# A change to a kernel

A Trainium2 kernel in raw Bass. Each change is traced through the code before it is run; then its result is given, and at the end why.

## The inputs

From the reference program:

~~~python
kernel_name = 'mk_cond_seq_d1_seqx_r2_a1fec1'
~~~

The reference program's inputs, by name, type and shape:

~~~text
x: float32 [32, 128, 512]
cond_1024: float32 [32, 512]
mask_BxSxSx11_ik0: int32 [32, 128, 128, 11]
L0_cond_W_self: float32 [512, 1024]
L0_cond_b_self: float32 [512]
L0_cond_w_bias: float32 [11]
L0_cond_b_bias: float32 []
L0_cond_Wq: float32 [2, 512, 512]
L0_cond_bq: float32 [2, 512]
L0_cond_Wk: float32 [2, 512, 512]
L0_cond_bk: float32 [2, 512]
L0_cond_Wout: float32 [2, 16, 32, 512]
L0_cond_bout: float32 [2, 512]
~~~

## The kernel

This version passes the check below. Parts that the changes do not touch are left out, as marked.

~~~python
from contextlib import ExitStack
import numpy as np
import concourse.bass as bass
from concourse import mybir
F32 = mybir.dt.float32
F32R = mybir.dt.float32r
I32 = mybir.dt.int32
ALU = mybir.AluOpType
ACT = mybir.ActivationFunctionType
AX_X = mybir.AxisListType.X
P = 128
NEG = -9000000000000000.0
def cond_gat_kernel(nc, xkT, xrT, xT, condT, member, adj, WvO, WqqT, b_self, w_bias, b_bias, WqT, bq, WkT, bk,
                    WoT, bout, v_dram, out):
    B, _, FC, N = xT.shape
    F = FC * P
    G, _, _, GB, R = xrT.shape
    L = w_bias.shape[1]
    M = N - R
    MP, DH, D = 32, 32, 2
    HP = F // (2 * DH)
    NB = N // 32
    TOK, REST, KT = GB * N, GB * R, B * M
    KH = KT // 2
# ... lines 25 to 27 left out
    with ExitStack() as ctx:
        def sb(name, shape, dt=F32, where=ctx):
            return where.enter_context(nc.sbuf_tensor(name, shape, dt))
        def sem(name):
            return ctx.enter_context(nc.semaphore(name))
        wv_hi, wv_lo = sb("wv_hi", [P, FC, FC, P], F32R), sb("wv_lo", [P, FC, FC, P], F32R)
        kT = sb("kT", [P, HP, KT])
# ... lines 35 to 40 left out
        bself_c, bq_c, bk_c = sb("bself_c", [P, FC]), sb("bq_c", [P, HP]), sb("bk_c", [P, HP])
        wb_r, bb_r = sb("wb_r", [P, L]), sb("bb_r", [P, 1])
        x_raw = sb("x_raw", [P, 2, FC, 2 * R])
# ... lines 44 to 50 stand in the diff
        t_red = [sb(f"t_red{k}", [P, HP * NB]) for k in range(3)]
        with ExitStack() as first:
            xk_hi, xk_lo = sb("xk_hi", [P, FC, KT], F32R, first), sb("xk_lo", [P, FC, KT], F32R, first)
# ... lines 54 to 58 left out
        sf_hi, sf_lo = sb("sf_hi", [P, FC, GB, N], F32R), sb("sf_lo", [P, FC, GB, N], F32R)
        sf = [sb(f"sf{k}", [P, FC, GB, N]) for k in range(2)]
        with ExitStack() as first:
            kv_hi, kv_lo = sb("kv_hi", [P, FC, KT], F32R, first), sb("kv_lo", [P, FC, KT], F32R, first)
        qT = sb("qT", [P, HP, TOK])
        x_res = sb("x_res", [P, 2, FC, N])
# ... lines 65 to 72 stand in the diff
        SLOTS = 10
        with ExitStack() as first:
            stage = [sb(f"stage{k}", [P, F], F32, first) for k in range(SLOTS)]
        w = [sb(f"w{k}", [P, HP * NB, 32]) for k in range(2)]
        psum = ctx.enter_context(nc.psum_tensor("psum", [P, 8, 512], F32))
        bank = [psum[:, k, :] for k in range(8)]
        aff = [psum[:, 0:2, :], psum[:, 2:4, :]]
        out_ps = bank[7]
        stage_full = [sem(f"stage_full{k}") for k in range(SLOTS)]
# ... lines 82 to 90 stand in the diff
        v_zeroed, w_zeroed, w_preset = sem("v_zeroed"), sem("w_zeroed"), sem("w_preset")
        w_rounded, w_split = sem("w_rounded"), sem("w_split")
        xk_rounded, xk_split, xk_split2 = sem("xk_rounded"), sem("xk_split"), sem("xk_split2")
        xk_paired, xk_summed, kv_sums_done, kv_onehot = sem("xk_paired"), sem("xk_summed"), sem("kv_sums_done"), sem("kv_onehot")
        cond_done, cond_rounded, cond_split = sem("cond_done"), sem("cond_rounded"), sem("cond_split")
        bk_scaled = sem("bk_scaled")
        kv_mm, kv_kept, kv_rounded, kv_split = sem("kv_mm"), sem("kv_kept"), sem("kv_rounded"), sem("kv_split")
        key_mm, key_kept = sem("key_mm"), sem("key_kept")
# ... lines 99 to 105 stand in the diff
                                                                  sem("s_maxed"), sem("s_shifted"), sem("s_exped"))
        s_summed, s_inverted, w_done, wt_done = sem("s_summed"), sem("s_inverted"), sem("w_done"), sem("wt_done")
# ... lines 108 to 114 stand in the diff
            return load if load < WQQ else load - FC
        def key_unit(i):
            pair, k = divmod(i, 4)
# ... lines 118 to 122 left out
        def early_freed(u):
            if u < NKV:
                return kv_kept, u + 1
            if u < NKV + NKEY:
# ... lines 127 to 137 stand in the diff
            half, hp = divmod(o, HP)
            return hp, slice(half * TOK // 2, (half + 1) * TOK // 2)
        def main_bank(u):
            return bank[RING[MAIN.index(u) % 3]]
        def main_freed(u):
# ... lines 143 to 150 stand in the diff
        def _(sp):
            def load_weight(i):
                slot = i % SLOTS
                if i >= SLOTS:
                    old = i - SLOTS
                    if WQQ <= old < WK:
                        sp.wait_ge(cond_done, 1)
# ... lines 158 to 163 left out
                elif i < WO:
                    half, c = divmod(i - WK, FC)
# ... lines 166 to 169 left out
                else:
                    half, c = divmod(i - WQ, FC)
                    src = WqT[c * P:(c + 1) * P, half * F:(half + 1) * F]
                sp.dma_start(stage[slot][:], src).then_inc(stage_full[slot], 16)
            def load_raw(g, h):
                if g > 0:
                    sp.wait_ge(x_split, (g - 1) * 2 + h + 1)
                    sp.wait_ge(x_paired, (g - 1) * 2 + h + 1)
# ... lines 178 to 186 stand in the diff
                    sp.wait_ge(s_added, (g - 1) * GB)
                for b2 in range(2):
# ... lines 189 to 207 stand in the diff
                    sp.wait_ge(stored[b % 2], i // 2 * 16)
                sp.dma_start(x_res[:, b % 2], xT[i]).then_inc(xres_full[b % 2], 16)
            def store(g, b):
                i = g * GB + b
                sp.wait_ge(result_done, i + 1)
                sp.dma_start(out[i], x_res[:, b % 2]).then_inc(stored[b % 2], 16)
# ... lines 214 to 227 left out
            sp.dma_start(bk_c[:], bk).then_inc(small_full, 16)
            sp.dma_start(bq_c[:], bq).then_inc(small_full, 16)
            sp.dma_start(wb_r[:], w_bias.partition_broadcast(P)).then_inc(small_full, 16)
            sp.dma_start(bb_r[:], b_bias.partition_broadcast(P)).then_inc(small_full, 16)
            for i in range(WK + 2, WO):
                load_weight(i)
            load_adj(0, 0)
            load_raw(0, 0)
# ... lines 236 to 277 stand in the diff
                    load_raw(n + 2, 0)
# ... lines 279 to 292 stand in the diff
        @block.tensor
        def _(pe):
            def three_pass(ps, a_hi, a_lo, b_hi, b_lo, ready=None, close=True):
                for c in range(FC):
# ... lines 297 to 300 left out
                    mm = nc.tensor.matmul(ps, a_lo(c), b_hi(c), start=False, stop=(close and c == FC - 1))
# ... lines 302 to 338 left out
            for c in range(FC):
                pe.wait_ge(stage_full[WQQ + c], 16)
                mm = nc.tensor.matmul(bank[7], cond_sb[:, c, :], stage[WQQ + c][:], start=(c == 0), stop=(c == FC - 1))
# ... lines 342 to 353 left out
            for i in range(NKEY):
                hp, h = key_unit(i)
                cols, toks = slice(hp * P, (hp + 1) * P), slice(h * KH, (h + 1) * KH)
                if i in (0, 2):
                    pe.wait_ge(kv_split, (h + 1) * FC)
                three_pass(early(NKV + i)[:, 0:KH], lambda c: wk_hi[:, c, cols], lambda c: wk_lo[:, c, cols],
                           lambda c: kv_hi[:, c, toks], lambda c: kv_lo[:, c, toks],
                           split_of(WK + hp // FC * FC) if h == 0 and hp % FC == 0 else None).then_inc(key_mm, 1)
            for i in range(NVAL):
                d, r = divmod(i, KB)
                toks = slice(r * P, (r + 1) * P)
                three_pass(early(NKV + NKEY + i), lambda c: kv_hi[:, c, toks], lambda c: kv_lo[:, c, toks],
                           lambda c: wo_hi[d][:, c, :], lambda c: wo_lo[d][:, c, :],
                           split_of(WO + d * FC) if r == 0 else None).then_inc(val_mm, 1)
# ... lines 368 to 374 stand in the diff
                return main_bank(u)
            def sums(g):
                ps = fresh(("sum", g, 0))
                pe.wait_ge(x_summed, (g + 1) * 2)
                nc.tensor.matmul(ps[:, 0:REST], ones[:], x_sum[:], start=True, stop=True).then_inc(sums_done, 1)
            def self_features(g, o):
                ps = fresh(("self", g, o))[:, 0:REST]
                cols = slice(o * P, (o + 1) * P)
# ... lines 383 to 388 left out
                nc.tensor.matmul(ps, cvec[:, cols], onehot[:, 0:REST], start=False, stop=True).then_inc(sf_mm, 1)
            def queries(g, o):
                hp, toks = query_span(g, o)
                ps = fresh(("query", g, o))[:, 0:toks.stop - toks.start]
# ... lines 393 to 398 stand in the diff
                           split_of(WQ + o // FC * FC) if g == 0 and o % FC == 0 else None).then_inc(q_mm, 1)
            def scores(g, b):
# ... lines 401 to 451 stand in the diff
                queries(n, 0)
                queries(n, 1)
                sums(n + 1)
# ... lines 455 to 464 left out
            for o in range(4):
                queries(n, o)
            attend(g, 1)
            for o in range(4, HP + 1):
# ... lines 469 to 475 stand in the diff
            attend(g, 3)
            for o in range(HP + 4, 2 * HP):
# ... lines 478 to 484 stand in the diff
        @block.scalar
        def _(act):
            def round_weight(i):
                act.wait_ge(stage_full[i % SLOTS], (i // SLOTS + 1) * 16)
                nc.scalar.activation(weight_hi(i), stage[i % SLOTS][:], ACT.Copy).then_inc(w_rounded, 1)
            def weight_hi(i):
                if i < WQQ:
                    return wv_hi[:, i].rearrange("p c f -> p (c f)")
                if i < WO:
                    half, c = divmod(i - WK, FC)
# ... lines 495 to 497 left out
                half, c = divmod(i - WQ, FC)
# ... lines 499 to 504 left out
            def key_out(i):
                hp, h = key_unit(i)
                act.wait_ge(key_mm, i + 1)
                dst = kT[:, hp, :].rearrange("p (b m) -> p m b", m=M)[:, h * (M // 2):(h + 1) * (M // 2), :]
                nc.scalar.activation(dst, bank[early_bank(NKV + i)][:, 0:KH].rearrange("p (m b) -> p m b", b=B),
                                     ACT.Identity, bias=bk_c[:, hp:hp + 1], scale=SCALE).then_inc(key_kept, 1)
# ... lines 511 to 517 stand in the diff
                if g > 0:
                    act.wait_ge(sf_mm, g * FC)
                nc.scalar.activation(x_hi[:, :, h * 2 * R:(h + 1) * 2 * R], x_raw[:, h], ACT.Copy).then_inc(x_rounded, 1)
            def fill_kv(g):
                src = sf_kv[:].rearrange("p c (m b) -> p c b m", b=B)[:, :, g * GB:(g + 1) * GB, :]
                if g == 0:
                    act.wait_ge(val_mm, NVAL)
                else:
                    act.wait_ge(q_mm, g * HP)
                if g > 1:
                    act.wait_ge(result_done, (g - 1) * GB)
                nc.scalar.activation(sf[g % 2][:, :, :, 0:M], src, ACT.Copy).then_inc(kv_filled, 1)
                nc.scalar.activation(sf_hi[:, :, :, 0:M], src, ACT.Copy).then_inc(kv_filled, 1)
# ... lines 531 to 538 stand in the diff
                    act.wait_ge(aff_done, g * GB)
                hp, toks = query_span(g, o)
                nc.scalar.activation(qT[:, hp, toks], main_bank(("query", g, o))[:, 0:toks.stop - toks.start], ACT.Identity,
                                     bias=bq_c[:, hp:hp + 1]).then_inc(q_kept, 1)
            def exponent(g, b):
                i = g * GB + b
                act.wait_ge(s_shifted, i + 1)
                nc.scalar.activation(s[i % 3][:, :, 0:M], s[i % 3][:, :, 0:M], ACT.Exp).then_inc(s_exped, 1)
# ... lines 547 to 590 left out
            for g in range(G - 1):
# ... lines 592 to 607 left out
                query_out(n, 2)
                exponent(g, 3)
# ... lines 610 to 629 stand in the diff
        def _(dve):
            def split_weight(i):
# ... lines 632 to 635 left out
                elif i < WO:
                    half, c = divmod(i - WK, FC)
# ... lines 638 to 640 left out
                else:
                    half, c = divmod(i - WQ, FC)
# ... lines 643 to 653 left out
            def kv_keep(u):
                h, o = divmod(u, FC)
                toks = slice(h * KH, (h + 1) * KH)
                dve.wait_ge(kv_mm, u + 1)
                nc.vector.tensor_scalar(sf_kv[:, o, toks], bank[early_bank(u)][:, 0:KH], bself_c[:, o:o + 1], None, ALU.add
# ... lines 659 to 677 stand in the diff
                                               op0=ALU.add, op1=ALU.add).then_inc(comb_done, 1)
                dve.wait_ge(comb_done, i + 1)
                dve.nop().then_inc(adj_step, 1)
            def combine(g, k):
                edge_count(g, k)
                edge_weight(g, k)
                edge_bias(g, k)
            def mark(g):
                dve.wait_ge(sums_done, g + 1)
                if g > 0:
                    dve.wait_ge(sf_mm, g * FC)
                else:
                    dve.wait_ge(kv_mm, NKV)
                nc.vector.scalar_tensor_tensor(
                    out=onehot[:, 0:REST].rearrange("p (b r) -> p b r", b=GB),
                    in0=main_bank(("sum", g, 0))[:, 0:REST].rearrange("p (b r) -> p b r", b=GB), scalar=0.0,
                    in1=ind[:, g * GB:(g + 1) * GB].unsqueeze(2).broadcast_to([P, GB, R]),
# ... lines 695 to 703 stand in the diff
                if i >= 3:
                    dve.wait_ge(w_done, i - 2)
                else:
                    dve.wait_ge(w_split, LOADS - FC)
                nc.vector.transpose(s[i % 3][:].rearrange("p a m -> p (a m)"), aff[b % 2].rearrange("p a n -> p (a n)")
                                    ).then_inc(s_done, 1)
            def top(g, b):
                i = g * GB + b
                dve.wait_ge(s_added, i + 1)
                nc.vector.tensor_reduce(t_red[i % 3][:], s[i % 3][:, :, 0:M], AX_X, ALU.max).then_inc(s_maxed, 1)
            def total(g, b):
                i = g * GB + b
                dve.wait_ge(s_exped, i + 1)
                nc.vector.tensor_reduce(t_red[i % 3][:], s[i % 3][:, :, 0:M], AX_X, ALU.add).then_inc(s_summed, 1)
            def invert(g, b):
                i = g * GB + b
                dve.wait_ge(s_summed, i + 1)
                nc.vector.reciprocal(t_red[i % 3][:], t_red[i % 3][:]).then_inc(s_inverted, 1)
            def turn_weights(g, b):
                i = g * GB + b
                dve.wait_ge(w_done, i + 1)
# ... lines 725 to 738 stand in the diff
                dve.wait_ge(xres_full[b % 2], (i // 2 + 1) * 16)
                slot = x_res[:, b % 2]
                nc.vector.scalar_tensor_tensor(out=slot, in0=sf[g % 2][:, :, b, :], scalar=0.0, in1=slot, op0=ALU.max,
                                               op1=ALU.add).then_inc(result_done, 1)
# ... lines 743 to 768 left out
            combine(0, 0)
            for i in range(FC, 2 * FC):
                split_weight(WO + i)
# ... lines 772 to 783 stand in the diff
                    add_heads(g - 1, 3)
                    result(g - 1, 3)
# ... lines 786 to 790 left out
                self_low(n, 1)
                invert(g, 0)
# ... lines 793 to 800 stand in the diff
                result(g, 0)
                turn_scores(g, 3)
# ... lines 803 to 827 left out
            invert(g, 2)
            total(g, 3)
# ... lines 830 to 865 stand in the diff
        @block.gpsimd
        def _(pool):
            def x_low(g, h):
                cols = slice(h * 2 * R, (h + 1) * 2 * R)
# ... lines 870 to 872 left out
            def x_fold(g, h):
                i = g * 2 + h
                pair = x_pair[:, 0:4 * R].rearrange("p (c t) -> p c t", c=2)
                pool.wait_ge(raw_full[h], (g + 1) * 16)
                if i == 0:
                    pool.wait_ge(kv_sums_done, 2)
                else:
                    pool.wait_ge(x_summed, i)
                nc.gpsimd.tensor_tensor(pair, x_raw[:, h, 0:2], x_raw[:, h, 2:4], ALU.add).then_inc(x_paired, 1)
                pool.wait_ge(x_paired, i + 1)
                if g > 0:
# ... lines 884 to 889 stand in the diff
                pool.wait_ge(kv_rounded, u + 1)
                nc.gpsimd.tensor_tensor(kv_lo[:, o, toks], sf_kv[:, o, toks], kv_hi[:, o, toks].bitcast(F32),
                                        ALU.subtract).then_inc(kv_split, 1)
            def add_comb(g, b):
                i = g * GB + b
                pool.wait_ge(s_done, i + 1)
                if b == 0:
                    pool.wait_ge(comb_full[g % 2], (g // 2 + 1) * 8 * 16)
                view = s[i % 3][:, :, 0:M].rearrange("p (h q) m -> p h q m", h=HP)
                nc.gpsimd.tensor_tensor(
                    view, view,
                    comb[g % 2][:, b, :].rearrange("p (q m) -> p q m", q=NB).unsqueeze(1).broadcast_to([P, HP, NB, M]),
                    ALU.add).then_inc(s_added, 1)
            def shift(g, b):
                i = g * GB + b
                pool.wait_ge(s_maxed, i + 1)
                nc.gpsimd.tensor_tensor(s[i % 3][:, :, 0:M], s[i % 3][:, :, 0:M],
                                        t_red[i % 3][:].unsqueeze(2).broadcast_to([P, HP * NB, M]),
                                        ALU.subtract).then_inc(s_shifted, 1)
            def normalise(g, b):
                i = g * GB + b
                pool.wait_ge(s_inverted, i + 1)
                if i >= 2:
                    pool.wait_ge(wt_done, i - 1)
                nc.gpsimd.tensor_tensor(w[i % 2][:, :, 0:M], s[i % 3][:, :, 0:M],
                                        t_red[i % 3][:].unsqueeze(2).broadcast_to([P, HP * NB, M]),
                                        ALU.mult).then_inc(w_done, 1)
# ... lines 917 to 922 left out
            for h in range(2):
                cols = slice(h * KH, (h + 1) * KH)
# ... lines 925 to 928 left out
                nc.gpsimd.tensor_tensor(pair, xk_raw[:, 0:2, cols], xk_raw[:, 2:4, cols], ALU.add).then_inc(xk_paired, 1)
                pool.wait_ge(xk_paired, h + 1)
                nc.gpsimd.tensor_tensor(pair[:, 0], pair[:, 0], pair[:, 1], ALU.add).then_inc(xk_summed, 1)
            for u in range(NKV):
                kv_part(u)
            for h in range(2):
# ... lines 935 to 955 stand in the diff
                normalise(g, 0)
                shift(g, 1)
                if n + 1 < G:
# ... lines 959 to 969 stand in the diff
                normalise(g, 3)
# ... lines 971 to 988 stand in the diff
    import concourse.bacc as _bacc
    from concourse import mybir as _mybir
# ... lines 991 to 993 left out
    adj = _np.asarray(inputs["mask_BxSxSx11_ik0"])
# ... lines 995 to 1000 left out
    Wout, bout = _np.asarray(inputs["L0_cond_Wout"]), _np.asarray(inputs["L0_cond_bout"])
    B, N, F = x.shape
    G, GB, M = _GROUPS, B // _GROUPS, 20
    D, L = Wq.shape[0], adj.shape[-1]
    FC, HP = F // 128, F // 64
    xT = x.reshape(B, N, FC, 128).transpose(0, 3, 2, 1)
    xk = x[:, :M].transpose(1, 0, 2).reshape(2, M // 2 * B, FC, 128).transpose(0, 3, 2, 1)
# ... lines 1008 to 1013 stand in the diff
    def pair_columns(a):
        return a.reshape(D, HP, 2, 32, F).transpose(4, 1, 2, 0, 3).reshape(F, D * F)
    member = _np.zeros((128, B), _np.float32)
    for _i in range(B):
        member[_i, _i] = member[B + _i, _i] = 1.0
# ... lines 1019 to 1032 stand in the diff
    arrays, args = {}, []
    for name, a in named.items():
# ... lines 1035 to 1041 stand in the diff
    return _np.ascontiguousarray(r.results[0]["out_dram"].transpose(0, 3, 2, 1)).reshape(B, N, F)
~~~

## The check

Each version is built for the chip and then run in the instruction-level simulator with its race detector on. The run must end, and the outputs must be finite and agree with the reference within bounds. A version can fail by a data race, a semaphore race, a deadlock, NaN or inf, wrong values, a read of memory that it has not written, or a refusal by the build. The simulator fills memory that was never written with NaN and refuses most reads of bytes that still belong to an earlier tile. The race detector takes semaphore waits and drains, with what follows from them, as order. Queue order serves between TensorE's matmuls and transposes, except in the row-tile case below; on another engine it does not order a compute instruction's write after an earlier compute instruction's read, whatever the distance. It also counts as data races, when nothing orders them, two engines on one PSUM bank and 32-partition quadrant, reads included; two matmuls from different row tiles of one tiling mode into one bank and quadrant; and two Pool instructions in which different Q7 cores both read or both write the same 16 partitions, the cores being counted from each operand's start partition. A wait on an engine's compute instruction covers its earlier compute instructions. Most reads of SBUF or PSUM bytes last written under another tensor's name are refused, padding included.

## Change 1, to the kernel above

~~~diff
--- before.py
+++ after.py
@@ -44,7 +44,7 @@
         x_hi, x_lo = sb("x_hi", [P, FC, REST], F32R), sb("x_lo", [P, FC, REST], F32R)
         x_pair = sb("x_pair", [P, 2 * KH])
         x_sum = sb("x_sum", [P, REST])
-        adj_sb = sb("adj_sb", [P, NB * M, L], I32)
+        adj_a = sb("adj_a", [P, NB * M, L], I32)
         count = sb("count", [P, NB * M])
         comb_c = [sb(f"comb_c{k}", [P, NB * M]) for k in range(2)]
         comb = [sb(f"comb{k}", [P, GB, NB * M]) for k in range(2)]
@@ -65,8 +65,8 @@
         with ExitStack() as first:
             wk_hi, wk_lo = sb("wk_hi", [P, FC, 2 * F], F32R, first), sb("wk_lo", [P, FC, 2 * F], F32R, first)
         s = [sb(f"s{k}", [P, HP * NB, 32]) for k in range(3)]
-        spare = sb("spare", [P, 2 * F])
-        v_bd = sb("v_bd", [P, GB, HP, 2 * DH])
+        adj_sb = [adj_a, sb("adj_b", [P, NB * M, L], I32)]
+        v_bd = [sb(f"v_bd{k}", [P, GB, HP, DH]) for k in range(2)]
         with ExitStack() as first:
             v_out = [sb(f"v_out{k}", [P, 2 * F], F32, first)[:, 0:F] for k in range(2)]
         wT = [sb(f"wT{k}", [P, HP, N]) for k in range(2)]
@@ -82,9 +82,9 @@
         xk_full = [sem(f"xk_full{c}") for c in range(FC + 2)]
         cond_full, mark_full, small_full, bout_full = sem("cond_full"), sem("mark_full"), sem("small_full"), sem("bout_full")
         raw_full = [sem(f"raw_full{k}") for k in range(2)]
-        adj_full, comb_full = sem("adj_full"), [sem(f"comb_full{k}") for k in range(2)]
+        adj_full, comb_full = [sem(f"adj_full{k}") for k in range(2)], [sem(f"comb_full{k}") for k in range(2)]
         v_out_free = [sem(f"v_out_free{k}") for k in range(2)]
-        v_full = sem("v_full")
+        v_full = [sem(f"v_full{k}") for k in range(2)]
         xres_full = [sem(f"xres_full{k}") for k in range(2)]
         stored = [sem(f"stored{k}") for k in range(2)]
         ones_ready = sem("ones_ready")
@@ -99,7 +99,8 @@
         val_mm, val_kept = sem("val_mm"), sem("val_kept")
         x_rounded, x_split, x_paired, x_summed = sem("x_rounded"), sem("x_split"), sem("x_paired"), sem("x_summed")
         sums_done, onehot_done = sem("sums_done"), sem("onehot_done")
-        sf_mm, sf_kept, sf_rounded, sf_split, kv_filled = sem("sf_mm"), sem("sf_kept"), sem("sf_rounded"), sem("sf_split"), sem("kv_filled")
+        sf_mm, sf_kept, sf_rounded, sf_split, kv_filled, kv_lowered = (
+            sem("sf_mm"), sem("sf_kept"), sem("sf_rounded"), sem("sf_split"), sem("kv_filled"), sem("kv_lowered"))
         q_mm, q_kept = sem("q_mm"), sem("q_kept")
         adj_step, comb_done = sem("adj_step"), sem("comb_done")
         aff_done, s_done, s_added, s_maxed, s_shifted, s_exped = (sem("aff_done"), sem("s_done"), sem("s_added"),
@@ -108,7 +109,7 @@
         pv_done, sf_added, result_done = sem("pv_done"), sem("sf_added"), sem("result_done")
         SMALLS = 4
         NKV, NKEY, NVAL = 2 * FC, 2 * HP, D * KB
-        WARM = 18
+        WARM = 12
         WV, WQQ, WK, WO, WQ = 0, 4, 8, 16, 24
         LOADS = 32
         def split_index(load):
@@ -127,11 +128,21 @@
                 return key_kept, u - NKV + 1
             return val_kept, u - NKV - NKEY + 1
         RING = (6, 4, 5)
-        MAIN = [("sum", 0, 0)]
-        for g in range(G):
-            ahead = 2 if g > 0 else 5
-            MAIN += [("self", g, o) for o in range(FC)] + [("query", g, o) for o in range(ahead)]
-            MAIN += [("sum", g + 1, 0)] * (g + 1 < G) + [("query", g, o) for o in range(ahead, HP * (1 + (g == G - 1)))]
+        MAIN = [("sum", 0, 0)] + [("self", 0, o) for o in range(FC)] + [("sum", 1, 0)] + [("query", 0, o) for o in range(HP)]
+        for g in range(G - 2):
+            n = g + 1
+            MAIN += [("self", n, o) for o in range(FC)] + [("heads", g, 0), ("query", n, 0), ("query", n, 1), ("sum", n + 1, 0),
+                                                           ("query", n, 2), ("query", n, 3), ("heads", g, 1), ("query", n, 4),
+                                                           ("query", n, 5), ("heads", g, 2), ("query", n, 6), ("query", n, 7),
+                                                           ("heads", g, 3)]
+        MAIN += [("self", G - 1, o) for o in range(FC)] + [("heads", G - 2, 0)] + [("query", G - 1, o) for o in range(4)]
+        MAIN += [("heads", G - 2, 1)] + [("query", G - 1, o) for o in range(4, 10)] + [("heads", G - 2, 2)]
+        MAIN += [("query", G - 1, o) for o in range(10, 12)] + [("heads", G - 2, 3)]
+        MAIN += [("query", G - 1, o) for o in range(12, 16)] + [("heads", G - 1, b) for b in range(GB)]
+        def flip(hp, b):
+            return 2 * (hp // 2 % 2) + b % 2
+        def head_slot(hp):
+            return hp // 2 % 2 * (HP // 2) + hp // 4 * 2 + hp % 2
         def query_span(g, o):
             if g < G - 1:
                 return o, slice(0, TOK)
@@ -143,8 +154,10 @@
             kind, g, o = u
             if kind == "sum":
                 return onehot_done, g + 1
+            if kind == "heads":
+                return sf_added, g * GB + o + 1
             if kind == "self":
-                return sf_rounded, g * FC + o + 1
+                return sf_split, g * FC + o + 1
             return q_kept, g * HP + o + 1
         block = ctx.enter_context(nc.Block())
         @block.sync
@@ -178,9 +191,11 @@
                 sp.dma_start(x_raw[:, h].rearrange("p c (b r) -> p c b r", b=2),
                              xrT[g, :, :, 2 * h:2 * h + 2, :]).then_inc(raw_full[h], 16)
             def load_adj(g, k):
-                if g * 2 + k > 0:
-                    sp.wait_ge(adj_step, (g * 2 + k - 1) * 5 + 3)
-                sp.dma_start(adj_sb[:].rearrange("p a l -> p (a l)"), adj[g, k]).then_inc(adj_full, 16)
+                if g > 0:
+                    sp.wait_ge(adj_step, ((g - 1) * 2 + k) * 5 + 3)
+                elif k == 1:
+                    sp.wait_ge(key_mm, NKEY)
+                sp.dma_start(adj_sb[k][:].rearrange("p a l -> p (a l)"), adj[g, k]).then_inc(adj_full[k], 16)
             def spread_comb(g, k):
                 sp.wait_ge(comb_done, g * 2 + k + 1)
                 if g > 1:
@@ -189,19 +204,15 @@
                     for e in range(2):
                         sp.dma_start(comb[g % 2][e * 2 * MP:(e + 1) * 2 * MP, 2 * k + b2, :],
                                      comb_c[k][b2 * 2 * MP:(b2 + 1) * 2 * MP, :]).then_inc(comb_full[g % 2], 16)
-            def v_slot(e, d, odd):
-                row = (2 * (e ^ odd) + d) * MP
-                return v_bd[row:row + MP].rearrange("p b (h q) f -> p (b h) q f", q=2)[:, :, odd, e * DH:(e + 1) * DH]
             def load_values(g):
-                if g > 0:
-                    sp.wait_ge(pv_done, g * GB)
-                for d in range(D):
-                    for e in range(2):
-                        for odd in range(2):
-                            sp.dma_start(v_slot(e, d, odd)[0:M],
-                                         v_dram[d, e, odd].rearrange("(m b) c -> m b c", b=B)
-                                         [:, g * GB:(g + 1) * GB, :].rearrange("m b (h f) -> m (b h) f", f=DH)
-                                         ).then_inc(v_full, 16)
+                if g > 1:
+                    sp.wait_ge(pv_done, (g - 1) * GB)
+                for e in range(2):
+                    for d in range(D):
+                        row = (2 * e + d) * MP
+                        sp.dma_start(v_bd[g % 2][row:row + M].rearrange("p b h f -> p b (h f)"),
+                                     v_dram[d, e].rearrange("(m b) c -> m b c", b=B)[:, g * GB:(g + 1) * GB, :]
+                                     ).then_inc(v_full[g % 2], 16)
             def load_res(g, b):
                 i = g * GB + b
                 if i >= 2:
@@ -236,42 +247,46 @@
             load_raw(0, 1)
             for i in range(WO, WO + FC):
                 load_weight(i)
-            load_adj(0, 1)
             spread_comb(0, 0)
             for i in range(WO + FC, LOADS):
                 load_weight(i)
+            load_adj(0, 1)
+            load_adj(1, 0)
             spread_comb(0, 1)
+            load_adj(1, 1)
             load_raw(1, 0)
             load_raw(1, 1)
-            load_adj(1, 0)
             for i in range(NVAL):
                 d, r = divmod(i, KB)
                 sp.wait_ge(val_kept, i + 1)
-                sp.dma_start(v_dram[d, :, :, r * P:(r + 1) * P, :].rearrange("e q p c -> p (e q) c"),
-                             v_out[i % 2].rearrange("p (k c) -> p k c", k=4)).then_inc(v_out_free[i % 2], 16)
+                for odd in range(2):
+                    sp.dma_start(v_dram[d ^ odd, :, r * P + odd:(r + 1) * P:2, :].rearrange("e p c -> p e c"),
+                                 v_out[i % 2][odd::2].rearrange("p (e c) -> p e c", e=2)).then_inc(v_out_free[i % 2], 16)
             load_res(0, 0)
             load_res(0, 1)
-            spread_comb(1, 0)
-            load_adj(1, 1)
-            sp.wait_ge(v_zeroed, 1)
-            for d in range(D):
-                for e in range(2):
-                    for odd in range(2):
-                        sp.dma_start(v_slot(e, d, odd)[M:M + 1], bout[d, e, odd:odd + 1]).then_inc(bout_full, 16)
+            sp.wait_ge(v_zeroed, 2)
             for k in range(2):
-                sp.wait_ge(v_out_free[k], 16 * (NVAL // 2))
+                for j in range(4):
+                    sp.dma_start(v_bd[k][j * MP + M:j * MP + M + 1].rearrange("p b h f -> p (b h f)"), bout[j:j + 1, :]
+                                 ).then_inc(bout_full, 16)
+            for k in range(2):
+                sp.wait_ge(v_out_free[k], 32 * (NVAL // 2))
             load_values(0)
             load_raw(2, 0)
             load_raw(2, 1)
+            load_values(1)
+            spread_comb(1, 0)
+            load_adj(2, 0)
             spread_comb(1, 1)
+            load_adj(2, 1)
             for g in range(G):
                 n = g + 1
                 if g > 0:
                     store(g - 1, 3)
                     load_res(g, 0)
                     load_res(g, 1)
-                if n + 1 < G:
-                    load_adj(n + 1, 0)
+                    if n < G:
+                        load_values(n)
                 store(g, 0)
                 load_res(g, 2)
                 if n + 2 < G:
@@ -279,14 +294,15 @@
                     load_raw(n + 2, 1)
                 if n + 1 < G:
                     spread_comb(n + 1, 0)
-                    load_adj(n + 1, 1)
+                if n + 2 < G:
+                    load_adj(n + 2, 0)
                 store(g, 1)
                 load_res(g, 3)
                 if n + 1 < G:
                     spread_comb(n + 1, 1)
+                if n + 2 < G:
+                    load_adj(n + 2, 1)
                 store(g, 2)
-                if n < G:
-                    load_values(n)
             store(G - 1, 3)
             for k in range(2):
                 sp.wait_ge(stored[k], 16 * G * GB // 2)
@@ -368,7 +384,10 @@
             def fresh(u):
                 i = MAIN.index(u)
                 if i >= 3:
-                    pe.wait_ge(*main_freed(MAIN[i - 3]))
+                    old = MAIN[i - 3]
+                    pe.wait_ge(*main_freed(old))
+                    if old[0] == "self":
+                        pe.wait_ge(sf_kept, old[1] * FC + old[2] + 1)
                 else:
                     last = max(v for v in range(NKV + NKEY + NVAL) if early_bank(v) == RING[i])
                     pe.wait_ge(*early_freed(last))
@@ -393,6 +412,7 @@
                 cols = slice(hp * P, (hp + 1) * P)
                 if o == 0:
                     pe.wait_ge(sf_split, (g + 1) * FC)
+                    pe.wait_ge(kv_lowered, g + 1)
                 three_pass(ps, lambda c: wq_hi[:, c, cols], lambda c: wq_lo[:, c, cols],
                            lambda c: sf_hi[:, c].rearrange("p b n -> p (b n)")[:, toks],
                            lambda c: sf_lo[:, c].rearrange("p b n -> p (b n)")[:, toks],
@@ -401,51 +421,55 @@
                 i = g * GB + b
                 if b == 0:
                     pe.wait_ge(q_kept, (g + 1) * HP)
-                elif g == G - 1 and b == GB // 2:
+                elif g == G - 1:
                     pe.wait_ge(q_kept, (g + 2) * HP)
-                if i >= 2:
-                    pe.wait_ge(s_done, i - 1)
+                if i > 0:
+                    pe.wait_ge(s_done, i)
                 else:
                     pe.wait_ge(val_kept, NVAL)
-                for hp in range(HP):
-                    cols = slice(hp // 2 * N, (hp // 2 + 1) * N)
-                    for j in range(4):
-                        to = (j ^ (hp % 2 * 2)) * MP
-                        mm = nc.tensor.matmul(aff[b % 2][to:to + M, hp % 2, cols], kT[j * MP:(j + 1) * MP, hp, i * M:(i + 1) * M],
-                                              qT[j * MP:(j + 1) * MP, hp, b * N:(b + 1) * N], start=True, stop=True)
-                mm.then_inc(aff_done, 1)
+                for r in range(4):
+                    for f in range(2):
+                        hp = r // 2 * 4 + f * 2 + r % 2
+                        cols = slice(r * N, (r + 1) * N)
+                        for k in range(2):
+                            for j in range(4):
+                                to = (j ^ flip(hp, b + k)) * MP
+                                mm = nc.tensor.matmul(
+                                    aff[k][to:to + M, f, cols], kT[j * MP:(j + 1) * MP, hp, (i + k) * M:(i + k + 1) * M],
+                                    qT[j * MP:(j + 1) * MP, hp, (b + k) * N:(b + k + 1) * N], start=True, stop=True)
+                mm.then_inc(aff_done, 2)
             def attend(g, b):
                 i = g * GB + b
+                own = fresh(("heads", g, b))
                 pe.wait_ge(wt_done, i + 1)
                 if b == 0:
-                    pe.wait_ge(v_full, (g + 1) * 16 * 8)
+                    pe.wait_ge(v_full[g % 2], (g // 2 + 1) * 16 * 4)
                     if g == 0:
                         pe.wait_ge(bout_full, 16 * 8)
                 if i > 0:
                     pe.wait_ge(sf_added, i)
                 for hp in range(HP):
-                    rows = slice(hp % 2 * 2 * DH, (hp % 2 + 1) * 2 * DH)
-                    mm = nc.tensor.matmul(out_ps[rows, hp // 2 * N:(hp // 2 + 1) * N], v_bd[:, b, hp, :],
-                                          wT[i % 2][:, hp % 2 * (HP // 2) + hp // 2, :], start=True, stop=True)
+                    f = hp // 2 % 2
+                    for e in range(2):
+                        rows, to = slice((e ^ f) * 2 * MP, ((e ^ f) + 1) * 2 * MP), (hp % 2 * 2 + e) * DH
+                        mm = nc.tensor.matmul((out_ps if f else own)[to:to + DH, hp // 4 * N:(hp // 4 + 1) * N],
+                                              v_bd[g % 2][rows, b, hp, :], wT[i % 2][rows, head_slot(hp), :],
+                                              start=True, stop=True)
                 mm.then_inc(pv_done, 1)
             sums(0)
             for o in range(FC):
                 self_features(0, o)
-            for o in range(5):
-                queries(0, o)
             sums(1)
-            for o in range(5, HP):
+            for o in range(HP):
                 queries(0, o)
             for g in range(G - 1):
                 n = g + 1
                 scores(g, 0)
                 self_features(n, 0)
                 self_features(n, 1)
-                scores(g, 1)
                 self_features(n, 2)
                 self_features(n, 3)
                 scores(g, 2)
-                scores(g, 3)
                 attend(g, 0)
                 if n == G - 1:
                     break
@@ -469,7 +493,6 @@
                 queries(n, o)
             scores(n, 0)
             queries(n, HP + 1)
-            scores(n, 1)
             attend(g, 2)
             queries(n, HP + 2)
             queries(n, HP + 3)
@@ -478,7 +501,6 @@
                 queries(n, o)
             scores(n, 2)
             attend(n, 0)
-            scores(n, 3)
             attend(n, 1)
             attend(n, 2)
             attend(n, 3)
@@ -511,7 +533,7 @@
             def value_out(i):
                 act.wait_ge(val_mm, i + 1)
                 if i >= 2:
-                    act.wait_ge(v_out_free[i % 2], i // 2 * 16)
+                    act.wait_ge(v_out_free[i % 2], i // 2 * 32)
                 nc.scalar.activation(v_out[i % 2], bank[early_bank(NKV + NKEY + i)], ACT.Copy).then_inc(val_kept, 1)
             def round_x(g, h):
                 act.wait_ge(raw_full[h], (g + 1) * 16)
@@ -531,8 +553,13 @@
             def self_out(g, o):
                 act.wait_ge(sf_mm, g * FC + o + 1)
                 ps = main_bank(("self", g, o))[:, 0:REST].rearrange("p (b r) -> p b r", b=GB)
-                nc.scalar.activation(sf[g % 2][:, o, :, M:N], ps, ACT.Identity, bias=bself_c[:, o:o + 1]).then_inc(sf_kept, 1)
+                last = o == FC - 1
+                if not last:
+                    nc.scalar.activation(sf[g % 2][:, o, :, M:N], ps, ACT.Identity, bias=bself_c[:, o:o + 1]).then_inc(sf_kept, 1)
                 nc.scalar.activation(sf_hi[:, o, :, M:N], ps, ACT.Identity, bias=bself_c[:, o:o + 1]).then_inc(sf_rounded, 1)
+                if last:
+                    act.wait_ge(sf_split, (g + 1) * FC)
+                    nc.scalar.activation(sf[g % 2][:, o, :, M:N], ps, ACT.Identity, bias=bself_c[:, o:o + 1]).then_inc(sf_kept, 1)
             def query_out(g, o):
                 act.wait_ge(q_mm, g * HP + o + 1)
                 if o == 0 and g > 0:
@@ -610,20 +637,18 @@
                 for o in range(3, HP):
                     query_out(n, o)
             g, n = G - 2, G - 1
-            for o in range(4):
+            for o in range(3):
                 query_out(n, o)
             exponent(g, 2)
+            query_out(n, 3)
             query_out(n, 4)
-            query_out(n, 5)
             exponent(g, 3)
-            for o in range(6, HP + 4):
+            for o in range(5, HP + 4):
                 query_out(n, o)
             exponent(n, 0)
-            query_out(n, HP + 4)
-            query_out(n, HP + 5)
             exponent(n, 1)
-            query_out(n, HP + 6)
-            query_out(n, HP + 7)
+            for o in range(HP + 4, 2 * HP):
+                query_out(n, o)
             exponent(n, 2)
             exponent(n, 3)
         @block.vector
@@ -659,19 +684,19 @@
                                         ).then_inc(kv_kept, 1)
             def edge_count(g, k):
                 i = g * 2 + k
-                dve.wait_ge(adj_full, (i + 1) * 16)
-                nc.vector.tensor_reduce(count[:], adj_sb[:], AX_X, ALU.add).then_inc(adj_step, 1)
+                dve.wait_ge(adj_full[k], (g + 1) * 16)
+                nc.vector.tensor_reduce(count[:], adj_sb[k][:], AX_X, ALU.add).then_inc(adj_step, 1)
             def edge_weight(g, k):
                 i = g * 2 + k
                 dve.wait_ge(adj_step, i * 5 + 1)
-                nc.vector.tensor_tensor(adj_sb[:].bitcast(F32), adj_sb[:],
+                nc.vector.tensor_tensor(adj_sb[k][:].bitcast(F32), adj_sb[k][:],
                                         wb_r[:].unsqueeze(1).broadcast_to([P, NB * M, L]), ALU.mult).then_inc(adj_step, 1)
             def edge_bias(g, k):
                 i = g * 2 + k
                 if i >= 2:
                     dve.wait_ge(comb_full[(g - 1) % 2], ((g - 1) // 2 * 8 + (k + 1) * 4) * 16)
                 dve.wait_ge(adj_step, i * 5 + 2)
-                nc.vector.tensor_reduce(comb_c[k][:], adj_sb[:].bitcast(F32), AX_X, ALU.add).then_inc(adj_step, 1)
+                nc.vector.tensor_reduce(comb_c[k][:], adj_sb[k][:].bitcast(F32), AX_X, ALU.add).then_inc(adj_step, 1)
                 nc.vector.tensor_scalar(count[:], count[:], 0.0, NEG, ALU.is_le, ALU.mult).then_inc(adj_step, 1)
                 dve.wait_ge(adj_step, i * 5 + 4)
                 nc.vector.scalar_tensor_tensor(out=comb_c[k][:], in0=comb_c[k][:], scalar=bb_r[:, 0:1], in1=count[:],
@@ -695,9 +720,10 @@
                     op0=ALU.not_equal, op1=ALU.mult).then_inc(onehot_done, 1)
             def self_low(g, o):
                 dve.wait_ge(sf_rounded, g * FC + o + 1)
-                dve.wait_ge(kv_filled, (g + 1) * 2)
-                nc.vector.tensor_tensor(sf_lo[:, o], sf[g % 2][:, o], sf_hi[:, o].bitcast(F32), ALU.subtract
-                                        ).then_inc(sf_split, 1)
+                ps = main_bank(("self", g, o))[:, 0:REST].rearrange("p (b r) -> p b r", b=GB)
+                nc.vector.scalar_tensor_tensor(out=sf_lo[:, o, :, M:N], in0=ps, scalar=bself_c[:, o:o + 1],
+                                               in1=sf_hi[:, o, :, M:N].bitcast(F32), op0=ALU.add, op1=ALU.subtract
+                                               ).then_inc(sf_split, 1)
             def turn_scores(g, b):
                 i = g * GB + b
                 dve.wait_ge(aff_done, i + 1)
@@ -725,14 +751,16 @@
                 if i >= 2:
                     dve.wait_ge(pv_done, i - 1)
                 else:
-                    dve.wait_ge(v_out_free[i], 16 * (NVAL // 2))
+                    dve.wait_ge(v_out_free[i], 32 * (NVAL // 2))
                 nc.vector.transpose(wT[i % 2][:].rearrange("p h n -> p (h n)"), w[i % 2][:].rearrange("p a m -> p (a m)")
                                     ).then_inc(wt_done, 1)
             def add_heads(g, b):
                 i = g * GB + b
                 dve.wait_ge(pv_done, i + 1)
-                own = sf[g % 2][:, :, b, :]
-                nc.vector.tensor_tensor(own, out_ps.rearrange("p (c n) -> p c n", c=FC), own, ALU.add).then_inc(sf_added, 1)
+                own = sf[g % 2][:, :, b, :].rearrange("p (c q) n -> p q c n", q=2)
+                k = RING[MAIN.index(("heads", g, b)) % 3]
+                both = psum[:, k::7 - k, 0:2 * N].rearrange("p q (c n) -> p q c n", c=2)
+                nc.vector.tensor_tensor(own, both, own, ALU.add).then_inc(sf_added, 1)
             def result(g, b):
                 i = g * GB + b
                 dve.wait_ge(sf_added, i + 1)
@@ -772,12 +800,12 @@
             combine(0, 1)
             for i in range(8):
                 split_weight(WQ + i)
-            combine(1, 0)
             mark(0)
             for o in range(FC):
                 self_low(0, o)
+            mark(1)
+            combine(1, 0)
             combine(1, 1)
-            mark(1)
             for g in range(G - 1):
                 n = g + 1
                 if g > 0:
@@ -793,8 +821,8 @@
                 top(g, 1)
                 self_low(n, 2)
                 turn_weights(g, 0)
+                self_low(n, 3)
                 turn_scores(g, 2)
-                self_low(n, 3)
                 total(g, 1)
                 add_heads(g, 0)
                 invert(g, 1)
@@ -830,36 +858,36 @@
             result(g, 1)
             invert(g, 3)
             turn_weights(g, 2)
+            turn_weights(g, 3)
             turn_scores(n, 0)
-            turn_weights(g, 3)
-            top(n, 0)
             turn_scores(n, 1)
             add_heads(g, 2)
+            top(n, 0)
             result(g, 2)
-            total(n, 0)
-            invert(n, 0)
             top(n, 1)
             add_heads(g, 3)
+            total(n, 0)
             result(g, 3)
-            turn_weights(n, 0)
+            invert(n, 0)
             total(n, 1)
             invert(n, 1)
+            turn_weights(n, 0)
             turn_weights(n, 1)
             turn_scores(n, 2)
+            turn_scores(n, 3)
             add_heads(n, 0)
+            top(n, 2)
             result(n, 0)
-            turn_scores(n, 3)
-            top(n, 2)
+            top(n, 3)
             add_heads(n, 1)
             result(n, 1)
-            top(n, 3)
             total(n, 2)
             invert(n, 2)
             total(n, 3)
+            invert(n, 3)
             turn_weights(n, 2)
-            invert(n, 3)
+            turn_weights(n, 3)
             add_heads(n, 2)
-            turn_weights(n, 3)
             result(n, 2)
             add_heads(n, 3)
             result(n, 3)
@@ -884,6 +912,10 @@
                     pool.wait_ge(sums_done, g)
                 nc.gpsimd.tensor_tensor(x_sum[:, h * 2 * R:(h + 1) * 2 * R], pair[:, 0], pair[:, 1], ALU.add
                                         ).then_inc(x_summed, 1)
+            def kv_low(g):
+                pool.wait_ge(kv_filled, (g + 1) * 2)
+                nc.gpsimd.tensor_tensor(sf_lo[:, :, :, 0:M], sf[g % 2][:, :, :, 0:M], sf_hi[:, :, :, 0:M].bitcast(F32),
+                                        ALU.subtract).then_inc(kv_lowered, 1)
             def kv_part(u):
                 h, o = divmod(u, FC)
                 toks = slice(h * KH, (h + 1) * KH)
@@ -935,21 +967,25 @@
                 x_low(0, h)
                 x_fold(0, h)
             pool.wait_ge(key_mm, NKEY)
-            nc.gpsimd.memset(v_bd[:], 0.0).then_inc(v_zeroed, 1)
+            for k in range(2):
+                nc.gpsimd.memset(v_bd[k][:], 0.0).then_inc(v_zeroed, 1)
+            for h in range(2):
+                x_fold(1, h)
             pool.wait_ge(w_split, LOADS - FC)
             for k in range(2):
                 nc.gpsimd.memset(w[k][:], 0.0).then_inc(w_zeroed, 1)
+            kv_low(0)
             pool.wait_ge(w_zeroed, 2)
             for k in range(2):
                 nc.gpsimd.memset(w[k][:, :, M:M + 1], 1.0).then_inc(w_preset, 1)
             pool.wait_ge(w_preset, 2)
             for h in range(2):
-                x_fold(1, h)
                 x_low(1, h)
             for h in range(2):
                 x_fold(2, h)
             for g in range(G - 1):
                 n = g + 1
+                kv_low(n)
                 add_comb(g, 0)
                 shift(g, 0)
                 add_comb(g, 1)
@@ -959,11 +995,15 @@
                     x_low(n + 1, 0)
                 add_comb(g, 2)
                 normalise(g, 1)
-                add_comb(g, 3)
-                shift(g, 2)
-                shift(g, 3)
                 if n + 1 < G:
+                    add_comb(g, 3)
+                    shift(g, 2)
+                    shift(g, 3)
                     x_low(n + 1, 1)
+                else:
+                    shift(g, 2)
+                    add_comb(g, 3)
+                    shift(g, 3)
                 normalise(g, 2)
                 if n + 2 < G:
                     x_fold(n + 2, 0)
@@ -971,18 +1011,13 @@
                 if n + 2 < G:
                     x_fold(n + 2, 1)
             g = G - 1
-            add_comb(g, 0)
-            shift(g, 0)
-            add_comb(g, 1)
-            normalise(g, 0)
-            shift(g, 1)
-            normalise(g, 1)
-            add_comb(g, 2)
-            shift(g, 2)
-            add_comb(g, 3)
-            normalise(g, 2)
-            shift(g, 3)
-            normalise(g, 3)
+            for b in range(0, GB, 2):
+                add_comb(g, b)
+                add_comb(g, b + 1)
+                shift(g, b)
+                shift(g, b + 1)
+                normalise(g, b)
+                normalise(g, b + 1)
 _GROUPS = 8
 def kernel(**inputs):
     import numpy as _np
@@ -1008,6 +1043,7 @@
     xr = x[:, M:].reshape(G, GB, N - M, FC, 128).transpose(0, 4, 3, 1, 2)
     both = _np.stack([adj[:, :, :M, :], adj[:, :M, :, :].transpose(0, 2, 1, 3)], axis=1)
     both = both.reshape(G, 2, 2, D, N // 32, 32, M, L).transpose(0, 1, 2, 3, 5, 4, 6, 7)
+    both = _np.stack([both[:, :, 0], both[:, :, 1, ::-1]], axis=2)
     both = both.reshape(G, 2, 128, N // 32 * M * L)
     def by_pair(a):
         return a.reshape(D, HP, 2, 32).transpose(2, 0, 3, 1).reshape(128, HP)
@@ -1019,14 +1055,19 @@
     cond4 = _np.zeros((F, 128), _np.float32)
     cond4[:, :B] = cond.T
     cond4[:, B:2 * B] = cond.T
-    bout2 = bout.reshape(D, 1, HP // 2, 2, 2, 32).transpose(0, 4, 3, 1, 2, 5)
-    bout2 = _np.broadcast_to(bout2, (D, 2, 2, GB, HP // 2, 32)).reshape(D, 2, 2, GB * HP // 2, 32)
+    flipped = _np.arange(HP) // 2 % 2
+    half = _np.arange(2)[:, None] ^ flipped[None, :]
+    pairs = _np.broadcast_to(_np.arange(HP)[None, :], (2, HP))
+    wo = Wout.reshape(D, HP, 2, 32, F)[:, pairs, half]
+    bo = bout.reshape(D, HP, 2, 32)[:, pairs, half]
+    bo = _np.stack([bo if b % 2 == 0 else bo[::-1] for b in range(GB)], axis=2)
+    bout2 = bo.transpose(1, 0, 2, 3, 4).reshape(2 * D, GB * F // 2)
     named = {
         "xkT": xk, "xrT": xr, "xT": xT, "condT": cond4, "member": member, "adj": both,
         "WvO": W_self[:, :F].reshape(FC, 128, FC, 128).transpose(0, 3, 2, 1), "WqqT": W_self[:, F:].T,
         "b_self": b_self.reshape(FC, 128).T, "w_bias": w_bias.reshape(1, L), "b_bias": b_bias.reshape(1, 1),
         "WqT": pair_columns(Wq), "bq": by_pair(bq), "WkT": pair_columns(Wk), "bk": by_pair(bk),
-        "WoT": Wout.reshape(D, HP // 2, 2, 2, 32, F).transpose(0, 5, 3, 2, 1, 4).reshape(D, F, F),
+        "WoT": wo.transpose(0, 4, 1, 2, 3).reshape(D, F, F),
         "bout": bout2,
     }
     nc = _bacc.Bacc("TRN2", target_bir_lowering=False, num_devices=1, dynamic_dma_scratch_size=1024)
@@ -1035,7 +1076,7 @@
         a = _np.ascontiguousarray(a)
         arrays[f"in_{name}_dram"] = a
         args.append(nc.dram_tensor(f"in_{name}_dram", a.shape, _mybir.dt.from_np(a.dtype), kind="ExternalInput").ap())
-    args.append(nc.dram_tensor("v_dram", (D, 2, 2, B * M, F // 4), _mybir.dt.float32, kind="Internal").ap())
+    args.append(nc.dram_tensor("v_dram", (D, 2, B * M, F // 2), _mybir.dt.float32, kind="Internal").ap())
     args.append(nc.dram_tensor("out_dram", xT.shape, _mybir.dt.float32, kind="ExternalOutput").ap())
     cond_gat_kernel(nc, *args)
     r = _run(nc, [arrays], core_ids=[0])
~~~

### Trace

1. The diff in order:
   - `adj_sb` becomes two buffers. `adj_a` stays in the old place and `adj_b` takes the place of `spare`.
   - `v_bd` becomes two buffers of [P, GB, HP, DH].
   - `adj_full` and `v_full` become pairs, and `kv_lowered` is added.
   - `WARM` goes from 18 to 12.
   - `MAIN` gains "heads" entries. `flip` and `head_slot` are added, and `main_freed` waits on `sf_split`.
   - Sync: `load_adj`, `load_values`, the v_dram stores, the bout loads and the issue order change.
   - PE: `scores` handles two batches and increments `aff_done` by 2. `attend` writes two banks.
   - ACT: `self_out` and the query/exponent order change. DVE: `self_low` reads PSUM, `add_heads` reads two banks, and the order moves.
   - Pool: `kv_low` is added and the order moves. Host: adj, Wout and bout are permuted.

2. Sizes. WQQ = 4 loads give FC = 4, F = 512 and HP = 8. `s` has HP·NB·32 = 8N elements and is filled from `aff` with 2·512, so N = 128 and NB = 4. M = 20, R = 108, GB = 4, G = 8, TOK = 512, KT = 640. The mask name says L = 11.

3. Scores: can two row tiles meet in one bank and quadrant? hp = r//2·4 + 2f + r%2, so hp//2%2 = f. With b even, flip = 2f + k. The bank is 2k+f and the quadrant is j^(2f+k), so each quadrant of a bank has a single j. For r=0, f=1, k=1: bank 3, j=0 goes to quadrant 3. For r=3, f=1, k=1: bank 3, j=0 goes to quadrant 3 again. No row-tile conflict.

4. Head slots: the transpose reads f·512 + r·128, giving slot 4f+r. `head_slot(hp)` = 4f + 2(r//2) + r%2, which is equal. Odd b swaps d through `flip`. The host's `both[:, :, 1, ::-1]` swaps the directions likewise, and `bo[::-1]` does it for bout. The values agree.

5. `aff_done`: one matmul adds 2, so waits of i+1 (1 and 2) are met together after both batches. `scores(g,2)` waits for `s_done` ≥ 4g+2, which frees both aff pairs. Last group: b=0 waits for `q_kept` ≥ 64 (half 0, batches 0 and 1), and b=2 waits for 72. The Trainium skill speaks of compute semaphores stepping by 1 and does not name 2 as refused.

6. Attend: bank 7 (f=1) gets row half e^1 in quadrant 2(hp%2)+e, and `own` gets half e, so each quadrant has one row tile. `psum[:, k::7-k, 0:2 * N]` gives banks 6,7, then 4,7, then 5,7. Chunk 2c+q matches hp//4 = c and f = q. K is 64, and the zero rows and the bias row at M are covered by `v_zeroed` and `bout_full`.

7. Ring: within a middle group sum(n+1) replaces heads(g,0), heads(g,1) replaces sum(n+1), and query(n,1) replaces self(n,3). `fresh` waits for both `sf_split` and `sf_kept` on self. DVE's `mark(n+1)` must precede `add_heads(g,1)`; that line is left out. The q1 wait on `sf_kept` puts ACT's write of `sf` before attend and add_heads. The printed parts show no cycle.

8. `self_low` and ACT both read the self bank. For o < 3, `sf_kept` is issued before `sf_rounded`, and DVE waits on the latter, which covers the former. For o = 3, ACT waits for `sf_split` before its second read. The bank is never read by two engines at once. `kv_low` waits for `kv_filled`, and `queries` waits for `kv_lowered`.

9. Adjacency: `load_adj(0,1)` waits for `key_mm` ≥ 16 because `adj_b` lies in the old wk space. Load 31 needs the split of 21, which DVE does before `combine(0,1)`, so SP reaches `load_adj(0,1)`. Closed as to progress.

10. Does the layout after `adj_b` still keep each alias apart? In bytes per partition from the base of wk: `wk_hi` and `wk_lo` are each 4·1024·4 = 16384, ending at 32768. Before the change, `s` 12288 + `spare` 4096 + `v_bd` 8192 + `v_out` 8192 = 32768. wT replaces `v_out` with the same 8192, so `stage0` began exactly at the end of wk.

11. After it, `s` 12288 + `adj_b` 80·11·4 = 3520 + `v_bd` 2·4096 = 8192 gives 24000. `v_out` or `wT` adds 8192 and ends at 32192. No other allocation stands between `wT` and `stage`. `stage0` therefore begins at 32192, and its first 576 bytes are the last 576 bytes of `wk_lo`: c = 3, columns 880 to 1023, which pairs hp 6 and 7 use. 3520 is a multiple of 64, so small padding does not restore the 576 bytes.

12. Who writes `stage0`? Loads 0, 10, 20 and 30. `wk_lo` c=3, half 1 comes from load 15. Load 10 is consumed before it, but load 20 comes next. SP issues it after `spread_comb(0, 0)`, whose wait is `comb_done` ≥ 1, and after the slot wait on load 10. Neither printed condition is `key_mm`; SP takes `sp.wait_ge(key_mm, NKEY)` only in `load_adj(0,1)`, which the diff places after all the loads.

13. Does something else force the keys to finish before load 20? `combine(0,0)` needs `adj_full[0]` and DVE only. The DVE lines before it are left out, but `kv_keep` needs `kv_mm`, not `key_mm`, and key output is on ACT. The key matmuls read `lambda c: wk_lo[:, c, cols]` for hp 6 and 7 last. The DMA of load 20 to `stage0` is thus unordered with those reads on the printed lines. The same overlap puts DVE's split of load 15 (a write) after its read of `stage0` for load 10, where queue order alone would not serve.

14. Weighing: the arithmetic of scores, attend, ring and host permutation holds. The fault is the stage base sliding 576 bytes into live `wk_lo`. The detector should meet it as a DMA write against the tensor-engine read (or DVE's split write). A refused read under another name is the second possibility, and wrong values come later. Left-out DVE waits could hide it, so some chance of passing remains. The forecast is a data race.

Verdict before the run: it fails with a data race (chance of passing: 27 in 100).

### Result

The version failed with a data race.

~~~text
RaceCondition: Single-core race (core 0)
WRITE(stage0) without proper synchronization with prior op READ(wk_lo) which is PE instruction #278, but this WRITE is only synchronized with PE instructions through #206. The current op is SDMA packets on HWDGE queue of SP (qSPDynamicHW) engines 0,1,2,3,4,5,6,7,8,9,10,11,12,13,14,15 (#40 on engine 0).
Prior Instruction I-822 :  PE Matmult out=[dt.float32@psum_set+512:[[4096, 128], [1, 320]]] in=[dt.float32r@kv_hi_set+1920:[[2560, 128], [1, 320]], dt.float32r@wk_lo_set+3840:[[4096, 128], [1, 128]]] start_tensor_calc=False stop_tensor_calc=True tile_size=(128, 128) tile_position=(0, 0)  update:S[key_mm]++1
Current Instruction I-104 :  SP DMACopy wait:S[w_split]>=7 out=[dt.float32@stage0_set:[[512, 128], [1, 512]]] in=[dt.float32@in_WoT_dram_set+262144:[[512, 128], [1, 512]]] queue=qSPDynamicHW mode=Copy oob_is_err=True cce_op=AluOpType.bypass single_packet=False ant_dge_precooked=True  update:S[stage_full0]+=16
~~~

## Trying a fix

Steps 11 to 13 found this: I-104 is load 20 writing `stage0`; I-822 is a key matmul, PE #278, reading `wk_lo`; the write is ordered only through #206. A repair can restore the missing 576 bytes; padding after `adj_b` also clears the DVE overlap.

~~~diff
--- before.py
+++ after.py
@@ -67,4 +67,5 @@
         s = [sb(f"s{k}", [P, HP * NB, 32]) for k in range(3)]
         adj_sb = [adj_a, sb("adj_b", [P, NB * M, L], I32)]
+        spare = sb("spare", [P, 2 * F - NB * M * L])
         v_bd = [sb(f"v_bd{k}", [P, GB, HP, DH]) for k in range(2)]
         with ExitStack() as first:
~~~

`spare` holds 1024 - 880 = 144 floats, 576 bytes, so `adj_b` and `spare` together fill 4096 bytes and `stage0` starts again at 32768, past `wk_lo`. The space total returns to that of the passing version, and nothing reads the padding. The remaining risk is a second fault that the early race hid, in the reordered loops or the semaphore counts; that leaves a pass somewhat more likely than not. Chance of passing: 62 in 100.

The patched version passed the check.

The run confirms that the layout with 144 floats of padding passes the simulator check; it was not run on a chip. The patch cures the fault: `stage0` is off `wk_lo` again and no wait is added, so load 20 can still go out before the keys are done. It gives up 576 bytes per partition and no part of the change. That it clears the DVE overlap follows from the arithmetic; no message showed that pair.

## Why change 1 failed

The rule is in the message: a write needs synchronization with another engine's prior read of the same bytes. The overview page of the Trainium skill calls unsynced concurrent access to the same memory a real hazard. Before the change these accesses needed no wait: the tensors over `wk_hi` and `wk_lo` summed to exactly their size, so the stages shared no byte with them.

On a chip, Wout data could replace key weights before PE reads them, so harm is possible; not run.

The trace in hindsight. The forecast before the run of the change was right. Steps 10 to 13 decided it. The message confirms the pair, load 20 and a key matmul of hp 6; it prints no addresses, so the 576 bytes come from the code's sizes, which agree with it. The result settles step 13's doubt whether left-out waits order load 20 after the key matmuls: they do not. Step 13's second pair, DVE's split of load 15 against the read of `stage0` for load 10, rests on left-out lines of `split_weight`; no message shows it, and in the patched version the overlap it needs is gone. Step 7's place of `mark` and step 9's claim of progress also rested partly on left-out lines, though the split of load 21 before `combine(0, 1)` is printed; for them the patched version shows a simulator pass only.

To carry over. When a buffer is resized or replaced inside a region that reuses freed SBUF space, add up the bytes to the next allocation. If its base moves down into the freed tensor, check that every write to the shared bytes, by either tensor, is ordered against the other's accesses. Here the racing write was the third load into `stage0`, not the first.
